# A change to a kernel

A Trainium2 kernel in raw Bass. Each change is traced through the code before it is run; then its result is given, and at the end why.

## The inputs

From the reference program:

~~~python
kernel_name = 'mk_adaln_d2_jaxref_r8_752cd1'
~~~

The reference program's inputs, by name, type and shape:

~~~text
L0_attn_x: float32 [4, 256, 256]
L0_attn_Wq: float32 [256, 2048]
L0_attn_Wk: float32 [256, 2048]
L0_attn_Wv: float32 [256, 2048]
L0_attn_Wz: float32 [256, 2048]
L0_attn_Wa: float32 [256, 16]
L0_attn_Wb: float32 [256, 16]
L0_attn_conv_q_w: float32 [2048, 4]
L0_attn_conv_k_w: float32 [2048, 4]
L0_attn_conv_v_w: float32 [2048, 4]
L0_attn_norm_w: float32 [2048]
L0_attn_Wout: float32 [2048, 256]
L0_ffn_lut: float32 [16]
L0_ffn_gate_idx: int32 [688, 256]
L0_ffn_up_idx: int32 [688, 256]
L0_ffn_down_idx: int32 [256, 688]
L0_c: float32 [4, 256]
L0_wmod: float32 [256, 1536]
L1_attn_wq_codes: float32 [256, 2048]
L1_attn_wq_scales: float32 [8, 2048]
L1_attn_bq: float32 [2048]
L1_attn_wk_codes: float32 [256, 2048]
L1_attn_wk_scales: float32 [8, 2048]
L1_attn_bk: float32 [2048]
L1_attn_wv_codes: float32 [256, 2048]
L1_attn_wv_scales: float32 [8, 2048]
L1_attn_bv: float32 [2048]
L1_attn_wo_codes: float32 [2048, 256]
L1_attn_wo_scales: float32 [64, 256]
L1_attn_bo: float32 [256]
L1_ffn_norm_w: float32 [256]
L1_ffn_gate_w: float32 [32, 256]
L1_ffn_w13: float32 [32, 256, 256]
L1_ffn_w2: float32 [32, 128, 256]
L1_ffn_shared_gate_w: float32 [256, 128]
L1_ffn_shared_up_w: float32 [256, 128]
L1_ffn_shared_down_w: float32 [128, 256]
L1_c: float32 [4, 256]
L1_wmod: float32 [256, 1536]
~~~

## The kernel

This version passes the check below. Parts that the changes do not touch are left out, as marked.

~~~python
from contextlib import ExitStack
import concourse.bass as bass
from concourse import mybir
ALU = mybir.AluOpType
ACT = mybir.ActivationFunctionType
AX = mybir.AxisListType
F32 = mybir.dt.float32
F32R = mybir.dt.float32r
I32 = mybir.dt.int32
U32 = mybir.dt.uint32
P = 128
B, S, D = 4, 256, 256
T = B * S
KC = D // P
NT = T // P
H, HD, TAPS = 16, 128, 4
PAD = TAPS - 1
BAND = T + B * PAD
INTER, LUT = 688, 16
MT = -(-INTER // P)
UPC = KC * INTER
LUTC = 2 * UPC + MT * D
LW = LUTC // (2 * H)
LTURN = LUT // 2
LPRE, LPOST = 4 * LW, 20 * LW
E, TOPK, CAP = 32, 4, 256
NE = E + 1
QKV = 3 * KC * P
EW = 3 * D
SCALE = float(HD) ** -0.5
assert LW * 2 * H == LUTC and HD == P
C_ID, C_ONE, C_INV, C_STRICT, C_MASK, C_SEAM, C_COS, C_SIN, C_IOTA, C_TOK = 0, 128, 256, 384, 512, 640, 643, 899, 1155, 1187
C_SEL = 1195
C_ALL = C_SEL + 4 * NT - 1
M_CW, M_NW, M_WBA, M_BQKV, M_BO, M_RMS, M_GW = 0, 192, 208, 272, 320, 322, 324
M_ALL = 324 + KC * E
def build(nc, a, out, b_rows, code_rows, lut_part):
    ctx = ExitStack()
    named = {}
    def sg(name):
        if name not in named:
            named[name] = ctx.enter_context(nc.semaphore(name))
        return named[name]
    def norm(tag, step, k=KC - 1):
        order = [t for t in ("n0", "r0", "n1", "n2", "n3", "n4")
                 if t not in {"mean": "r0 n4", "centred": "r0 n4", "scaled": "r0 n4", "out": "r0 n4", "sq": "r0", "var": "r0", "rows": "r0", "rows_sb": "r0"}
                 .get(step, "").split()]
        if step in ("centred", "sq", "scaled", "out"):
            return sg("norm_" + step), order.index(tag) * KC + k + 1
        return sg("norm_" + step), order.index(tag) + 1
    def sb(name, cols, dt=F32):
        return ctx.enter_context(nc.sbuf_tensor(name, [P, cols], dt))[:, :]
    def twice(name, cols):
        with nc.sbuf_tensor(name, [P, cols], F32) as t:
            plain = t[:, :]
        return plain, sb(name + "_r", cols, F32R)
    with ctx:
        psum = ctx.enter_context(nc.psum_tensor("psum", [P, 8 * 512], F32))[:, :]
        def bank(i, n=512):
            return psum[:, i * 512:i * 512 + n]
        x_t, h_t = sb("x_t", KC * T), sb("h_t", KC * T)
        cst, par_in = sb("cst", C_ALL), sb("par_in", M_ALL)
        lut_w, lut_w_r = twice("lut_w", LUTC)
        ident, ones, inv_d = cst[:, C_ID:C_ID + P], cst[:, C_ONE:C_ONE + P], cst[:, C_INV:C_INV + P]
        strict, mask, seam = cst[:, C_STRICT:C_STRICT + P], cst[:, C_MASK:C_MASK + P], cst[:, C_SEAM:C_SEAM + PAD]
        cos_t, sin_t = cst[:, C_COS:C_COS + S], cst[:, C_SIN:C_SIN + S]
        iota_e, tok_id = cst[:, C_IOTA:C_IOTA + E], cst[:, C_TOK:C_TOK + NT]
        small = sb("small", 680)
        used = [0]
        def few(n):
            v = small[:, used[0]:used[0] + n]
            used[0] += n
            assert used[0] <= 640
            return v
        mod = [few(6 * KC * B), few(6 * KC * B)]
        msgn, mabs = few(6 * KC * B), few(6 * KC * B)
        stat, rstd, neg_half = few(NT), few(NT), few(2 * NT)
        ct = [few(KC * B), few(KC * B)]
        a_tok, a_head = few(H * NT), few(NT)
        ssq_s, rqk0, rqk1 = few(2 * NT), few(2 * NT), few(2 * NT)
        rqk = [rqk0, rqk1]
        ss_all = few(H * NT)
        nmax, rsum, rinv = few(8), few(8), few(8)
        lut = few(LUT)
        a_star = few(2)
        ARENA = 24580
        arena, arena_r = twice("arena", ARENA)
        G, halves = twice("G", H * T)
        def carve(*sizes, base=0, of=arena):
            o, v = base, []
            for n in sizes:
                v.append(of[:, o:o + n])
                o += n
            assert o <= ARENA, o
            return v
        UW = B * (S + PAD)
        (uq, uk, uv, cq, ck, cv0, cv1, swq, swk, qr, kr, sqq, sqk, sz0, sz1, gate, gm, A, v_tok, rows_sb,
         wh0, wh1, lidx, lt_all, lacc) = carve(
            UW, UW, UW, T, T, T, T, T, T, T, T, T, T, T, T, BAND, BAND, BAND, T, P,
            4 * KC * P, 4 * KC * P, LW, LTURN * LW, LW)
        w0_h, w0_l = carve(3 * KC * P, 3 * KC * P, base=ARENA - 6 * KC * P, of=arena_r)
        u, c_ = {"q": uq, "k": uk, "v": uv}, {"q": cq, "k": ck}
        sw, rot, sqr = {"q": swq, "k": swk}, {"q": qr, "k": kr}, {"q": sqq, "k": sqk}
        cv, sz, wh = [cv0, cv1], [sz0, sz1], [wh0, wh1]
        lt = [lt_all[:, j * LW:j * LW + LW] for j in range(LTURN)]
        lidx_i = lidx.bitcast(I32)
        wmod = [G[:, 0:KC * 6 * D], G[:, KC * 6 * D:2 * KC * 6 * D]]
        ba_sb = G[0:2 * H, 2 * KC * 6 * D:2 * KC * 6 * D + T]
        (pre_idx, pre_tmp) = carve(LPRE, LUT * LPRE, base=5 * T)
        ln_c, ln_sq, ln_b, rb, gsb, hsb0, hsb1, post_idx, post_tmp = carve(KC * T, KC * T, T, T, T, T, T, LPOST, 2 * LPOST)
        post = [post_tmp[:, j * LPOST:j * LPOST + LPOST] for j in range(2)]
        (wout,) = carve(H * D, base=ARENA - 6 * KC * P - (LTURN + 2) * LW - 8 * KC * P)
        hsb = [hsb0, hsb1]
        QK = 2 * KC * P
        (qh0, qh1, ql0, ql1, k_h, k_l, vh0, vh1, vl0, vl1) = carve(*[T] * 10, of=arena_r)
        p0, p1 = carve(512, 512, base=10 * T)
        pt_h, pt_l = carve(4 * 512, 4 * 512, base=11 * T, of=arena_r)
        code, scl, w10, w11 = carve(QKV, QKV, QKV, QKV, base=15 * T)
        wqh0, wqh1, wql0, wql1 = carve(QK, QK, QK, QK, base=15 * T + 4 * QKV, of=arena_r)
        (wo_c,) = carve(H * D, base=15 * T + 4 * QKV + 4 * QK)
        (wo_s,) = carve(H * D, base=9 * T)
        hh_h, hh_l = lut_w_r[:, 0:KC * T], lut_w_r[:, KC * T:2 * KC * T]
        q_h, q_l, v_h, v_l = [qh0, qh1], [ql0, ql1], [vh0, vh1], [vl0, vl1]
        prob, w1, w1_h, w1_l = [p0, p1], [w10, w11], [wqh0, wqh1], [wql0, wql1]
        (xr, we0, we1, cb0, cb1, sg0, sg1, aa0, aa1, ov, code_t, oh, lg, ex, mk, eqs, pos, tot, m8, mi, mif) = carve(
            KC * T, EW, EW, T, T, T, T, T, T, T, T, NT * E, NT * E, NT * E, NT * E, NT * E, NT * E, NT * E,
            NT * 8, NT * 8, NT * 8, base=5 * T)
        we, code_b, sgl, aa = [we0, we1], [cb0, cb1], [sg0, sg1], [aa0, aa1]
        xr_h, xr_l = halves[:, 0:KC * T], halves[:, KC * T:2 * KC * T]
        aa_h = [halves[:, (2 * KC + i) * T:(2 * KC + i + 1) * T] for i in range(2)]
        aa_l = [halves[:, (2 * KC + 2 + i) * T:(2 * KC + 3 + i) * T] for i in range(2)]
        eh = [halves[:, (2 * KC + 4) * T + i * EW:(2 * KC + 4) * T + i * EW + EW] for i in range(2)]
        el = [halves[:, (2 * KC + 4) * T + (2 + i) * EW:(2 * KC + 4) * T + (3 + i) * EW] for i in range(2)]
        t_star = small[0:1, 640:640 + NE].bitcast(I32)
        def chunk(t, k):
            return t[:, k * T:(k + 1) * T]
        def by_batch(v):
            return v.rearrange("p (b s) -> p b s", b=B)
        def by_tile(v, n=P):
            return v.rearrange("p (i t) -> p i t", t=n)
        def over_cols(v, n):
            return v.unsqueeze(2).broadcast_to([P, v.shape[1], n])
        def over_tiles(v, n):
            return v.unsqueeze(1).broadcast_to([P, n, v.shape[1]])
        def modv(l, w, k, b):
            c = (w * KC + k) * B + b
            return mod[l][:, c:c + 1]
        SA, CA, GA, SB_, CB, GB = range(6)
        block = ctx.enter_context(nc.Block())
        def mean_pe(pe, tag, changed=None):
            for k in range(KC):
                if changed is not None:
                    pe.wait_ge(sg("x_new"), KC * changed + k + 1)
                for n in range(2):
                    i = nc.tensor.matmul(bank(n), inv_d, x_t[:, k * T + n * 512:k * T + n * 512 + 512],
                                         start=(k == 0), stop=(k == KC - 1))
            i.then_inc(norm(tag, "mean")[0], 1)
        def select(i):
            return cst[:, C_SEL + 2 * NT - 1 - i:C_SEL + 4 * NT - 1 - i]
        def var_pe(pe, tag):
            for k in range(KC):
                pe.wait_ge(*norm(tag, "sq", k))
                for t in range(NT):
                    i = nc.tensor.matmul(bank(2)[0:2 * NT, 0:P], select(t), ln_sq[:, k * T + t * P:k * T + t * P + P],
                                         start=(t == 0 and k == 0), stop=(t == NT - 1 and k == KC - 1))
            i.then_inc(norm(tag, "rows")[0], 1)
            pe.wait_ge(*norm(tag, "rows_sb"))
            nc.tensor.transpose(bank(3)[:, 0:2 * NT], ln_b[0:2 * NT, 0:P], ident[0:2 * NT, 0:2 * NT])\
                .then_inc(norm(tag, "var")[0], 1)
        def spread_pe(pe, tag):
            pe.wait_ge(*norm(tag, "diag"))
            for n in range(2):
                i = nc.tensor.matmul(bank(4 + n), ones, ln_b[:, n * 512:n * 512 + 512], start=True, stop=True)
            i.then_inc(norm(tag, "spread")[0], 1)
        def square_act(act, tag, src, ready):
            for k in range(KC):
                act.wait_ge(*norm(*ready, k))
                nc.scalar.activation(chunk(ln_sq, k), chunk(src, k), ACT.Square).then_inc(norm(tag, "sq")[0], 1)
        def centre_dve(dve, tag):
            dve.wait_ge(*norm(tag, "mean"))
            for k in range(KC):
                nc.vector.tensor_tensor(chunk(ln_c, k), chunk(x_t, k), psum[:, 0:T], ALU.subtract)\
                    .then_inc(norm(tag, "centred")[0], 1)
        def stat_dve(dve, tag, eps):
            dve.wait_ge(*norm(tag, "rows"))
            nc.vector.tensor_copy(ln_b[0:2 * NT, 0:P], bank(2)[0:2 * NT, 0:P]).then_inc(norm(tag, "rows_sb")[0], 1)
            dve.wait_ge(*norm(tag, "var"))
            nc.vector.tensor_scalar(stat, bank(3)[:, 0:NT], 1.0 / D, eps, ALU.mult, ALU.add).then_inc(norm(tag, "stat")[0], 1)
        def diag_dve(dve, tag):
            dve.wait_ge(*norm(tag, "rstd"))
            nc.vector.tensor_tensor(by_tile(ln_b), over_tiles(ident, NT), over_cols(rstd, P), ALU.mult)\
                .then_inc(norm(tag, "diag")[0], 1)
        def rstd_pool(pool, tag):
            pool.wait_ge(*norm(tag, "stat"))
            nc.gpsimd.tensor_tensor(rstd, stat, neg_half[:, 0:NT], ALU.pow).then_inc(norm(tag, "rstd")[0], 1)
        def modulate_dve(dve, tag, l, w_shift, w_scale):
            dve.wait_ge(*norm(tag, "spread"))
            for k in range(KC):
                nc.vector.tensor_tensor(chunk(ln_c, k), chunk(ln_c, k), psum[:, 4 * 512:4 * 512 + T], ALU.mult)\
                    .then_inc(norm(tag, "scaled")[0], 1)
            for k in range(KC):
                dve.wait_ge(*norm(tag, "scaled", k))
                for b in range(B):
                    c = slice(k * T + b * S, k * T + b * S + S)
                    i = nc.vector.tensor_scalar(h_t[:, c], ln_c[:, c], modv(l, w_scale, k, b), modv(l, w_shift, k, b),
                                                ALU.mult, ALU.add)
                i.then_inc(norm(tag, "out")[0], 1)
        def layer_norm_dve(dve, tag, l, w_shift, w_scale):
            centre_dve(dve, tag)
            stat_dve(dve, tag, 1e-5)
            diag_dve(dve, tag)
            modulate_dve(dve, tag, l, w_shift, w_scale)
        def layer_norm_pe(pe, tag, changed):
            mean_pe(pe, tag, changed)
            var_pe(pe, tag)
            spread_pe(pe, tag)
        def residual_dve(dve, done, l, w, y, k):
            for b in range(B):
                c = slice(k * T + b * S, k * T + b * S + S)
                i = nc.vector.scalar_tensor_tensor(x_t[:, c], y[:, c], modv(l, w, k, b), x_t[:, c], ALU.mult, ALU.add)
            i.then_inc(sg(done), 1)
        def post_sum(eng, ops, j, done, c):
            tail = lut_w[:, LUTC - LPOST:LUTC][:, c]
            if j > 1:
                eng.wait_ge(sg(done), j - 1)
            ops.tensor_tensor(tail, post[0][:, c] if j == 1 else tail, post[j % 2][:, c], ALU.add).then_inc(sg(done), 1)
        def slot(i):
            return psum[:, i * T:i * T + T]
        def s_block(i):
            return psum[:, 4 * 512 + i * P:4 * 512 + i * P + P]
        def s_seam(b):
            return psum[:, 4 * 512 + T + b * PAD:4 * 512 + T + b * PAD + PAD]
        def turns0(eng, turn):
            turn(0, 0, 0, (1, "next"))
            turn(1, 0, 1, (1, 2, "next"))
            with eng.Fori(1, H // 2 - 1) as i:
                turn(2 * i, i, 0, (1, 2, 3, "next"))
                turn(2 * i + 1, i, 1, (1, 2, 3, "next"))
            turn(H - 2, H // 2 - 1, 0, (1, 2, 3, "next"))
            turn(H - 1, H // 2 - 1, 1, (1, 2, 3))
            turn(H, H // 2, 0, (2, 3))
            turn(H + 1, H // 2, 1, (3,))
        def turns1(eng, turn):
            turn(0, 0, 0, (1,))
            turn(1, 0, 1, (1, 2))
            with eng.Fori(1, H // 2) as i:
                turn(2 * i, i, 0, (1, 2))
                turn(2 * i + 1, i, 1, (1, 2))
            turn(H, H // 2, 0, (2,))
        def since(h, n):
            return not isinstance(h, int) or h >= n
        def evens(h):
            return min(h + 1, H) if isinstance(h, int) else h + 1
        @block.sync
        def _(sp):
# ... lines 256 to 267 left out
            sp.wait_ge(sg("lut_pre"), LUT - 1)
            sp.dma_start(lut_part[:, 0:LPRE], pre_tmp[:, 0:LPRE]).then_inc(sg("lut_part"), 16)
            sp.wait_ge(sg("ba_sb"), 1)
            sp.dma_start(b_rows, ba_sb[0:H, :]).then_inc(sg("b_rows"), 16)
            sp.wait_ge(sg("b_rows"), 16)
            sp.wait_ge(sg("lut_part"), 16)
            def lut_out(h, hh):
                sp.wait_ge(sg("a0_lut_add"), LTURN * (h + 1))
                sp.dma_start(lut_part[:, bass.ds(LPRE + hh * LW, LW)], lacc).then_inc(sg("a0_lut_out"), 16)
            def turn(h, hh, par, ahead):
                if since(h, 1):
# ... lines 279 to 303 left out
            sp.dma_start(wout, a["w_out"]).then_inc(sg("in_wout"), 16)
            sp.dma_start(lut_w[:, 0:LUTC - LPOST], lut_part).then_inc(sg("lut_part"), 16)
            sp.wait_ge(sg("a0_gT_sb"), H)
            sp.dma_start(post_idx.bitcast(I32), a["idx_post"]).then_inc(sg("in_idx"), 16)
# ... lines 308 to 310 left out
            def load1(h):
                sp.dma_start(code, a["qkv_codes"][h]).then_inc(sg("a1_code"), 16)
                for g in range(4):
                    sp.dma_start(scl[32 * g:32 * g + 32, :], a["qkv_scales"][h][g:g + 1, :].broadcast_to([32, QKV]))\
                        .then_inc(sg("a1_code"), 16)
# ... lines 316 to 323 left out
            def load_up(e, par):
                sp.dma_start(we[par][:, 0:2 * D], a["w_moe"][e][:, 0:2 * D]).then_inc(sg(f"moe_w13_{par}"), 16)
            def load_down(e, par):
                sp.dma_start(we[par][:, 2 * D:EW], a["w_moe"][e][:, 2 * D:EW]).then_inc(sg(f"moe_w2_{par}"), 16)
            def load_code(e, par):
                sp.dma_start(code_b[par], code_rows[bass.ds(e, 1), :].broadcast_to([P, T])).then_inc(sg(f"moe_c{par}"), 16)
# ... lines 330 to 341 left out
            def load_e(e, par, ahead=True):
                sp.wait_ge(sg("moe_act"), 2 * (e - 1))
                load_code(e, par)
                sp.wait_ge(sg("moe_w2_lo"), e - 1)
                load_down(e, par)
                if ahead:
                    sp.wait_ge(sg("moe_w13_lo"), e + 1)
                    load_up(e + 2, par)
# ... lines 350 to 361 left out
            def modulation(l):
                pe.wait_ge(sg("silu_c"), 2)
                pe.wait_ge(sg(f"in_wmod{l}"), 16)
                for f in range(6 * KC):
                    for k in range(KC):
                        i = nc.tensor.matmul(bank(6 + l)[:, f * B:f * B + B],
                                             wmod[l][:, k * 6 * D + f * P:k * 6 * D + f * P + P],
                                             ct[l][:, k * B:k * B + B], start=(k == 0), stop=(k == KC - 1))
                i.then_inc(sg("mod_ps"), 1)
# ... lines 371 to 376 left out
            def by_halves(dst, w_h, w_l, x_h, x_l, start, stop):
                nc.tensor.matmul(dst, w_l, x_h, start=start, stop=False, skip_group_check=True)
                nc.tensor.matmul(dst, w_h, x_l, start=False, stop=False, skip_group_check=True)
                return nc.tensor.matmul(dst, w_h, x_h, start=False, stop=stop, skip_group_check=True)
# ... lines 381 to 392 left out
            def project(dst, w, rows, n_w=KC):
                for n in range(2):
                    for k in range(n_w):
                        i = nc.tensor.matmul(dst[0:rows, n * 512:n * 512 + 512], w(k),
                                             h_t[:, k * T + n * 512:k * T + n * 512 + 512],
                                             start=(k == 0), stop=(k == n_w - 1))
                return i
            def project_by_halves(dst, w_h, w_l, j):
                for n in range(2):
                    for k in range(KC):
                        w, c = slice((j * KC + k) * P, (j * KC + k) * P + P), slice(k * T + n * 512, k * T + n * 512 + 512)
                        i = by_halves(dst[:, n * 512:n * 512 + 512], w_h[:, w], w_l[:, w], hh_h[:, c], hh_l[:, c],
                                      k == 0, k == KC - 1)
                return i
            pe.wait_ge(sg("in_lo"), KC)
            def turn(h, hh, par, st):
                def w(j, k):
                    return wh[par][:, (j * KC + k) * P:(j * KC + k) * P + P]
# ... lines 411 to 490 left out
            def out_project(w, between=lambda: None):
                for m in range(KC):
                    for n in range(2):
                        for h in range(H):
                            i = nc.tensor.matmul(bank(2 * m + n), w[:, h * D + m * P:h * D + m * P + P],
                                                 G[:, h * T + n * 512:h * T + n * 512 + 512], start=(h == 0), stop=(h == H - 1))
                    i.then_inc(sg("attn_out"), 1)
                    if m == 0:
                        between()
# ... lines 500 to 505 left out
            def down(m):
                r = min(P, INTER - m * P)
                pe.wait_ge(sg("f_h"), m + 1)
                for o in range(KC):
                    for n in range(2):
                        i = nc.tensor.matmul(bank(4 + 2 * o + n), lut_w[0:r, 2 * UPC + m * D + o * P:2 * UPC + m * D + o * P + P],
                                             hsb[m % 2][0:r, n * 512:n * 512 + 512], start=(m == 0), stop=(m == MT - 1))
                    i.then_inc(sg("f_down"), 1)
# ... lines 514 to 529 left out
                def w(j, k):
                    return w1[par][:, (j * KC + k) * P:(j * KC + k) * P + P]
                def scores(b):
                    if b < 2:
                        if since(h, 2):
                            pe.wait_ge(sg("a1_exp"), 4 * (h - 2) + b + 3)
                    else:
                        pe.wait_ge(sg("a1_exp"), 4 * (h - 1) + b - 1)
                    for i in range(2):
                        c = slice(b * S + i * P, b * S + i * P + P)
                        m = by_halves(bank(4 + b % 2)[:, i * S:i * S + S], q_h[old][:, c], q_l[old][:, c],
                                      k_h[:, b * S:b * S + S], k_l[:, b * S:b * S + S], True, True)
                    m.then_inc(sg("a1_S"), 1)
                def turned(b):
                    pe.wait_ge(sg("a1_norm"), 4 * (h - 1) + b + 1)
                    if b >= 2 or since(h, 2):
                        pe.wait_ge(sg("a1_pt_lo"), 4 * (h - 1) + b - 1)
                    for i in range(2):
                        for j in range(2):
                            t = nc.tensor.transpose(bank(6 + b % 2)[:, j * S + i * P:j * S + i * P + P],
                                                    prob[b % 2][:, i * S + j * P:i * S + j * P + P], ident)
                    t.then_inc(sg("a1_T"), 1)
# ... lines 552 to 571 left out
                def v_tiles(ts):
                    for t in ts:
                        for k in range(KC):
                            i = nc.tensor.matmul(slot(0)[:, t * P:t * P + P], h_t[:, k * T + t * P:k * T + t * P + P],
                                                 w(2, k), start=(k == 0), stop=(k == KC - 1))
                    return i
# ... lines 578 to 610 left out
            def up_e(e, par):
                pe.wait_ge(sg("moe_w13_hi"), e + 1)
                pe.wait_ge(sg("moe_w13_lo"), e + 1)
                for j, (ready, done) in enumerate((("moe_silu", "moe_g"), ("moe_gu", "moe_u"))):
                    if since(e, 1):
                        pe.wait_ge(sg(ready), e)
                    for n in range(2):
                        for k in range(KC):
                            w, c = slice(k * D + j * P, k * D + j * P + P), slice(k * T + n * 512, k * T + n * 512 + 512)
                            i = by_halves(slot(j)[:, n * 512:n * 512 + 512], eh[par][:, w], el[par][:, w], xr_h[:, c], xr_l[:, c],
                                          k == 0, k == KC - 1)
                    i.then_inc(sg(done), 1)
# ... lines 623 to 635 left out
            def down_e(e, par, first=False, last=False):
                pe.wait_ge(sg("moe_w2_hi"), e + 1)
                pe.wait_ge(sg("moe_w2_lo"), e + 1)
                pe.wait_ge(sg("moe_hi"), e + 1)
                pe.wait_ge(sg("moe_lo"), e + 1)
                for m in range(KC):
                    for n in range(2):
                        w, c = slice(2 * D + m * P, 2 * D + m * P + P), slice(n * 512, n * 512 + 512)
                        i = by_halves(bank(4 + 2 * m + n), eh[par][:, w], el[par][:, w], aa_h[par][:, c], aa_l[par][:, c],
                                      first, last)
                    if last or m == KC - 1:
                        i.then_inc(sg("moe_down"), 1)
# ... lines 648 to 669 left out
            def upper0(h, hh, par):
                act.wait_ge(sg(f"a0_w{par}"), 16 * (hh + 1))
                nc.scalar.activation(w0_h, wh[par][:, 0:3 * KC * P], ACT.Copy).then_inc(sg("w_hi"), 1)
# ... lines 673 to 679 left out
                def cw(w, j):
                    return par_in[:, bass.ds(M_CW + (w * H + h) * TAPS + j, 1)]
# ... lines 682 to 720 left out
                        nc.scalar.activation(sqr[s], c_[s], ACT.Square).then_inc(sg("a0_sq_" + s), 1)
                    act.wait_ge(sg("a0_z"), h + 1)
                    if since(h, 2):
                        act.wait_ge(sg("a0_gT"), h - 1)
                    nc.scalar.activation(sz[par], slot(1), ACT.Silu).then_inc(sg("a0_silu_z"), 1)
                if 2 in st:
                    act.wait_ge(sg("a0_vT"), h)
                    if since(h, 2):
                        act.wait_ge(sg("a0_o"), h - 1)
                    act.wait_ge(sg("a0_rqk"), h)
                    for i in range(NT):
                        c = slice(i * P, i * P + P)
                        m = nc.scalar.activation(v_tok[:, c], slot(0)[:, c], ACT.Copy,
                                                 scale=rqk[1 - par][:, NT + i:NT + i + 1])
                    m.then_inc(sg("a0_v_tok"), 1)
                if 1 in st:
                    act.wait_ge(sg("a0_ab"), h + 1)
                    nc.scalar.activation(gate, gate, ACT.Tanh, scale=0.5).then_inc(sg("a0_tanh"), 1)
                if 2 in st:
                    act.wait_ge(sg("a0_o"), h)
                    if since(h, 2):
                        act.wait_ge(sg("a0_sqo"), h - 1)
                    for i in range(NT):
                        if i == NT // 2:
                            m.then_inc(sg("a0_sqo_lo"), 1)
                            act.wait_ge(sg("a0_g_hi"), h)
                        m = nc.scalar.activation(sqq[:, i * P:i * P + P], slot(1)[:, i * P:i * P + P], ACT.Square, scale=rqk[1 - par][:, i:i + 1],
                                                 accum_out=ss_all[:, bass.ds((h - 1) * NT + i, 1)])
                    m.then_inc(sg("a0_sqo"), 1)
            turns0(act, turn)
            act.wait_ge(*norm("r0", "spread"))
            nc.scalar.activation(rb, psum[:, 4 * 512:4 * 512 + T], ACT.Copy).then_inc(sg("rms_sb"), 1)
            square_act(act, "n1", ln_c, ("n1", "centred"))
            for m in range(MT):
                r = min(P, INTER - m * P)
                act.wait_ge(sg("f_g"), m + 1)
                if m:
                    act.wait_ge(sg("f_h"), m)
                nc.scalar.activation(gsb[0:r, :], slot(0)[0:r, :], ACT.Silu).then_inc(sg("f_silu"), 1)
            square_act(act, "n2", ln_c, ("n2", "centred"))
            def turn1(h, hh, par, st):
                old = 1 - par
                def expo(b):
                    n = 4 * (h - 1) + b
                    act.wait_ge(sg("a1_nmax"), n + 1)
                    if b >= 2:
                        act.wait_ge(sg("a1_T"), n - 1)
                    elif since(h, 2):
                        act.wait_ge(sg("a1_T"), n - 1)
                    for i in range(2):
                        e = nc.scalar.activation(prob[b % 2][:, i * S:i * S + S], bank(4 + b % 2)[:, i * S:i * S + S], ACT.Exp,
                                                 bias=nmax[:, 2 * b + i:2 * b + i + 1], scale=SCALE,
                                                 accum_out=rsum[:, 2 * b + i:2 * b + i + 1])
                    e.then_inc(sg("a1_exp"), 1)
                def pt_upper(b):
                    act.wait_ge(sg("a1_T"), 4 * (h - 1) + b + 1)
                    nc.scalar.activation(pt_h[:, b * 512:b * 512 + 512], bank(6 + b % 2), ACT.Copy).then_inc(sg("a1_pt_hi"), 1)
                if 1 in st:
                    act.wait_ge(sg("a1_wmul"), h + 1)
                    nc.scalar.activation(w1_h[par], w1[par][:, 0:QK], ACT.Copy).then_inc(sg("w_hi"), 1)
                if 2 in st:
                    expo(0)
                    expo(1)
                if 1 in st:
                    act.wait_ge(sg("a1_q"), h + 1)
                    nc.scalar.activation(q_h[par], slot(0), ACT.Identity, bias=par_in[:, bass.ds(M_BQKV + h, 1)])\
                        .then_inc(sg("a1_hi"), 1)
                if 2 in st:
                    pt_upper(0)
                    expo(2)
                    pt_upper(1)
                    expo(3)
                if 1 in st:
                    act.wait_ge(sg("a1_k"), h + 1)
                    nc.scalar.activation(k_h, slot(1), ACT.Identity, bias=par_in[:, bass.ds(M_BQKV + H + h, 1)])\
                        .then_inc(sg("a1_hi"), 1)
                if 2 in st:
                    pt_upper(2)
                    pt_upper(3)
                if 1 in st:
                    act.wait_ge(sg("a1_v"), h + 1)
                    nc.scalar.activation(v_h[par], slot(0), ACT.Copy).then_inc(sg("a1_hi"), 1)
            for k in range(KC):
                act.wait_ge(*norm("n2", "out", k))
                nc.scalar.activation(chunk(hh_h, k), chunk(h_t, k), ACT.Copy).then_inc(sg("in_hi"), 1)
            turns1(act, turn1)
            square_act(act, "n3", ln_c, ("n3", "centred"))
            square_act(act, "n4", h_t, ("n3", "out"))
            def upper_13(e, par, hh):
                act.wait_ge(sg(f"moe_w13_{par}"), 16 * (hh + 1))
                if since(e, 2):
                    act.wait_ge(sg("moe_u"), e - 1)
                nc.scalar.activation(eh[par][:, 0:2 * D], we[par][:, 0:2 * D], ACT.Copy).then_inc(sg("moe_w13_hi"), 1)
            act.wait_ge(sg("attn_out"), 2 * KC)
            upper_13(0, 0, 0)
            upper_13(1, 1, 0)
            act.wait_ge(sg("xr"), 1)
            nc.scalar.activation(xr_h, xr, ACT.Copy).then_inc(sg("in_hi"), 1)
            act.wait_ge(sg("moe_shifted"), 1)
            nc.scalar.activation(ex, lg, ACT.Exp).then_inc(sg("moe_exp"), 1)
            act.wait_ge(sg("moe_codeT_ps"), 1)
            act.wait_ge(sg("pool_set"), 4)
            nc.scalar.activation(code_t[0:E, :], psum[0:E, 4 * 512:4 * 512 + T], ACT.Copy).then_inc(sg("moe_codeT"), 1)
            def expert(e, par, hh, ahead=True):
                act.wait_ge(sg("moe_g"), e + 1)
                if since(e, 2):
                    act.wait_ge(sg("moe_gu"), e - 1)
                nc.scalar.activation(sgl[par], slot(0), ACT.Silu).then_inc(sg("moe_silu"), 1)
                act.wait_ge(sg(f"moe_w2_{par}"), 16 * (hh + 1))
                if since(e, 2):
                    act.wait_ge(sg("moe_down"), e - 1)
                nc.scalar.activation(eh[par][:, 2 * D:EW], we[par][:, 2 * D:EW], ACT.Copy).then_inc(sg("moe_w2_hi"), 1)
                act.wait_ge(sg("moe_act"), 2 * (e + 1))
                nc.scalar.activation(aa_h[par], aa[par], ACT.Copy).then_inc(sg("moe_hi"), 1)
                if ahead:
                    upper_13(e + 2, par, hh + 1)
            expert(0, 0, 0)
            expert(1, 1, 0)
            with act.Fori(1, NE // 2 - 1) as i:
                expert(2 * i, 0, i)
                expert(2 * i + 1, 1, i)
            expert(NE - 3, 0, NE // 2 - 1)
            expert(NE - 2, 1, NE // 2 - 1, ahead=False)
            expert(NE - 1, 0, NE // 2, ahead=False)
        @block.vector
        def _(dve):
            def modulation(l):
                dve.wait_ge(sg("mod_ps"), l + 1)
                n = KC * B
                done = sg("mod")
                nc.vector.tensor_copy(mod[l], bank(6 + l)[:, 0:6 * n]).then_inc(done, 1)
                dve.wait_ge(done, 4 * l + 1)
                for w in (CA, CB):
                    nc.vector.tensor_scalar(mod[l][:, w * n:w * n + n], mod[l][:, w * n:w * n + n], 1.0, None, ALU.add)
                for w in (GA, GB):
                    g = slice(w * n, w * n + n)
                    nc.vector.tensor_scalar(msgn[:, g], mod[l][:, g], 0.0, 2.0, ALU.is_ge, ALU.mult)
                    i = nc.vector.tensor_scalar(mabs[:, g], mod[l][:, g], -1.0, 0.25, ALU.mult, ALU.max)
                i.then_inc(done, 1)
                dve.wait_ge(done, 4 * l + 2)
                for w in (GA, GB):
                    g = slice(w * n, w * n + n)
                    i = nc.vector.tensor_tensor(mabs[:, g], mabs[:, g], mod[l][:, g], ALU.max)
                i.then_inc(done, 1)
                dve.wait_ge(done, 4 * l + 3)
                for w in (GA, GB):
                    g = slice(w * n, w * n + n)
                    i = nc.vector.scalar_tensor_tensor(mod[l][:, g], msgn[:, g], -1.0, mabs[:, g], ALU.add, ALU.mult)
                i.then_inc(done, 1)
                dve.wait_ge(done, 4 * l + 4)
            dve.wait_ge(sg("in_x"), 32)
            centre_dve(dve, "n0")
            modulation(0)
            stat_dve(dve, "n0", 1e-5)
            diag_dve(dve, "n0")
            dve.wait_ge(sg("in_par"), 32)
            dve.wait_ge(sg("in_idx"), 16)
            for j in range(LUT):
                nc.vector.tensor_scalar(pre_tmp[:, j * LPRE:j * LPRE + LPRE], pre_idx.bitcast(I32), float(j), lut[:, j:j + 1],
                                        ALU.is_equal, ALU.mult).then_inc(sg("lut_tmp"), 1)
            modulate_dve(dve, "n0", 0, SA, CA)
            for k in range(KC):
                dve.wait_ge(sg("in_hi"), k + 1)
                nc.vector.tensor_tensor(chunk(hh_l, k), chunk(h_t, k), chunk(hh_h, k).bitcast(F32), ALU.subtract)\
                    .then_inc(sg("in_lo"), 1)
            modulation(1)
            dve.wait_ge(sg("ba_ps"), 2)
            nc.vector.tensor_copy(a_tok.rearrange("p (h i) -> p h i", i=NT),
                                  bank(6)[:, 0:NT * 2 * H].rearrange("p (i c) -> p c i", c=2 * H)[:, H:2 * H, :])\
                .then_inc(sg("a_sb"), 1)
            dve.wait_ge(sg("in_par"), 32)
            def turn(h, hh, par, st):
                def conv(w, s, dst):
                    dve.wait_ge(sg("a0_tap_" + s), h + 1)
                    for j in range(1, TAPS):
                        if j > 1:
                            dve.wait_ge(sg("a0_conv_" + s), 3 * h + j - 1)
                        nc.vector.scalar_tensor_tensor(by_batch(dst), by_batch(u[s])[:, :, j:j + S],
                                                       par_in[:, bass.ds(M_CW + (w * H + h) * TAPS + j, 1)],
                                                       by_batch(dst), ALU.mult, ALU.add).then_inc(sg("a0_conv_" + s), 1)
                def rope(s, n):
                    dve.wait_ge(sg("a0_rs_" + s), n)
                    nc.vector.tensor_tensor(rot[s], rot[s], sw[s], ALU.add).then_inc(sg("a0_rope_" + s), 1)
                def look(js):
                    for j in js:
                        if j == 0 and par == 0:
                            dve.wait_ge(sg("a0_idx"), 16 * (hh + 1))
                        if j == 0 and since(h, 1):
                            dve.wait_ge(sg("a0_lut_add"), LTURN * h)
                        n = par * LTURN + j
                        nc.vector.tensor_scalar(lt[j], lidx_i, float(n), lut[:, n:n + 1], ALU.is_equal, ALU.mult)\
                            .then_inc(sg("a0_lut_tmp"), 1)
                def seams(t):
                    return t[:, T:BAND].rearrange("p (b j) -> p b j", j=PAD)
                if 2 in st:
                    dve.wait_ge(sg("a0_tanh"), h)
                    nc.vector.scalar_tensor_tensor(by_tile(gm[:, 0:T]), by_tile(gate[:, 0:T]), 1.0, over_tiles(mask, NT),
                                                   ALU.add, ALU.mult)
                    nc.vector.scalar_tensor_tensor(seams(gm), seams(gate), 1.0, over_tiles(seam, B), ALU.add, ALU.mult)\
                        .then_inc(sg("a0_gm"), 1)
                if 1 in st:
                    conv(0, "q", cq)
                if 2 in st:
                    rope("k", h)
                    dve.wait_ge(sg("a0_ssqT"), h)
                    if since(h, 2):
                        dve.wait_ge(sg("a0_rqk"), h - 1)
                    nc.vector.tensor_scalar(ssq_s, bank(7)[:, P:P + 2 * NT], 1e-24, None, ALU.max).then_inc(sg("a0_ssq_s"), 1)
                if 1 in st:
                    look(range(0, LTURN // 2))
                    conv(1, "k", ck)
                if 2 in st:
                    dve.wait_ge(sg("a0_S"), h)
                    dve.wait_ge(sg("a0_gm"), h)
                    if since(h, 2):
                        dve.wait_ge(sg("a0_o"), h - 1)
                    nc.vector.tensor_tensor(A, psum[:, 4 * 512:4 * 512 + BAND], gm, ALU.mult).then_inc(sg("a0_A"), 1)
                if 1 in st:
                    conv(2, "v", cv[par])
                    rope("q", h + 1)
                    look(range(LTURN // 2, LTURN))
                    dve.wait_ge(sg("a0_ssq"), h + 1)
                    if since(h, 1):
                        dve.wait_ge(sg("a0_ssqT"), h)
                    nc.vector.tensor_copy(rows_sb[0:2 * NT, :], bank(7)[0:2 * NT, 0:P]).then_inc(sg("a0_rows_sb"), 1)
                if 2 in st:
                    dve.wait_ge(sg("a0_o"), h)
                    dve.wait_ge(sg("a0_silu_z"), h)
                    for n in range(NT):
                        i = (n + NT // 2) % NT
                        if n == NT // 2:
                            m.then_inc(sg("a0_g_hi"), 1)
                            dve.wait_ge(sg("a0_sqo_lo"), h)
                        c = slice(i * P, i * P + P)
                        m = nc.vector.scalar_tensor_tensor(sz[1 - par][:, c], slot(1)[:, c], rqk[1 - par][:, i:i + 1],
                                                           sz[1 - par][:, c], ALU.mult, ALU.mult)
                    m.then_inc(sg("a0_g"), 1)
            turns0(dve, turn)
            dve.wait_ge(sg("a0_sqo"), H)
            nc.vector.tensor_reduce(stat, ss_all.rearrange("p (h i) -> p i h", i=NT), AX.X, ALU.add).then_inc(sg("rms_sum"), 1)
            dve.wait_ge(sg("rms_sum"), 1)
            nc.vector.tensor_scalar(stat, stat, 1.0 / (H * HD), 1e-6, ALU.mult, ALU.add).then_inc(norm("r0", "stat")[0], 1)
            diag_dve(dve, "r0")
            dve.wait_ge(sg("in_idx"), 32)
            for j in range(LUT):
                if j >= len(post):
                    dve.wait_ge(sg("lut_post_pool"), max(1, j - len(post)))
                    dve.wait_ge(sg("lut_post_dve"), max(1, j - len(post)))
                nc.vector.tensor_scalar(post[j % 2], post_idx.bitcast(I32), float(j), lut[:, j:j + 1],
                                        ALU.is_equal, ALU.mult).then_inc(sg("lut_tmp"), 1)
                if j:
                    dve.wait_ge(sg("lut_tmp"), LUT + j + 1)
                    post_sum(dve, nc.vector, j, "lut_post_dve", slice(0, LPOST // 2))
            for k in range(KC):
                dve.wait_ge(sg("attn_out"), k + 1)
                if k == 0:
                    dve.wait_ge(sg("rms_sb"), 1)
                nc.vector.tensor_tensor(chunk(ln_c, k), slot(k), rb, ALU.mult).then_inc(sg("y"), 1)
                dve.wait_ge(sg("y"), k + 1)
                residual_dve(dve, "x_new", 0, GA, ln_c, k)
            dve.wait_ge(sg("x_new"), KC)
            layer_norm_dve(dve, "n1", 0, SB_, CB)
            for m in range(MT):
                r = min(P, INTER - m * P)
                dve.wait_ge(sg("f_u"), m + 1)
                dve.wait_ge(sg("f_silu"), m + 1)
                if m >= 2:
                    dve.wait_ge(sg("f_down"), KC * (m - 1))
                nc.vector.tensor_tensor(hsb[m % 2][0:r, :], slot(1)[0:r, :], gsb[0:r, :], ALU.mult).then_inc(sg("f_h"), 1)
            for k in range(KC):
                dve.wait_ge(sg("f_down"), KC * (MT - 1) + k + 1)
                residual_dve(dve, "x_new", 0, GB, psum[:, 4 * 512:8 * 512], k)
            dve.wait_ge(sg("x_new"), 2 * KC)
            layer_norm_dve(dve, "n2", 1, SA, CA)
            for k in range(KC):
                dve.wait_ge(sg("in_hi"), KC + k + 1)
                nc.vector.tensor_tensor(chunk(hh_l, k), chunk(h_t, k), chunk(hh_h, k).bitcast(F32), ALU.subtract)\
                    .then_inc(sg("in_lo"), 1)
            def turn1(h, hh, par, st):
                old = 1 - par
                def peak(b):
                    n = 4 * (h - 1) + b
                    m = nmax[:, 2 * b:2 * b + 2]
                    dve.wait_ge(sg("a1_S"), n + 1)
                    nc.vector.tensor_reduce(m, by_tile(bank(4 + b % 2), S), AX.X, ALU.max).then_inc(sg("a1_max"), 1)
                    dve.wait_ge(sg("a1_max"), n + 1)
                    nc.vector.tensor_scalar(m, m, -SCALE, None, ALU.mult).then_inc(sg("a1_nmax"), 1)
                def normed(b):
                    n = 4 * (h - 1) + b
                    dve.wait_ge(sg("a1_exp"), n + 1)
                    nc.vector.reciprocal(rinv[:, 2 * b:2 * b + 2], rsum[:, 2 * b:2 * b + 2]).then_inc(sg("a1_rinv"), 1)
                    dve.wait_ge(sg("a1_rinv"), n + 1)
                    for i in range(2):
                        p = prob[b % 2][:, i * S:i * S + S]
                        m = nc.vector.tensor_scalar(p, p, rinv[:, 2 * b + i:2 * b + i + 1], None, ALU.mult)
                    m.then_inc(sg("a1_norm"), 1)
                def lower(n, dst, src, upper, bias=None):
                    dve.wait_ge(sg("a1_hi"), 3 * h + n)
                    if bias is None:
                        m = nc.vector.tensor_tensor(dst, src, upper.bitcast(F32), ALU.subtract)
                    else:
                        m = nc.vector.scalar_tensor_tensor(dst, src, par_in[:, bass.ds(M_BQKV + bias, 1)], upper.bitcast(F32),
                                                           ALU.add, ALU.subtract)
                    m.then_inc(sg("a1_lo"), 1)
                def pt_lower(b):
                    c = slice(b * 512, b * 512 + 512)
                    dve.wait_ge(sg("a1_pt_hi"), 4 * (h - 1) + b + 1)
                    nc.vector.tensor_tensor(pt_l[:, c], bank(6 + b % 2), pt_h[:, c].bitcast(F32), ALU.subtract)\
                        .then_inc(sg("a1_pt_lo"), 1)
                if 2 in st:
                    peak(0)
                    peak(1)
                    normed(0)
                    normed(1)
                if 1 in st:
                    lower(1, q_l[par], slot(0), q_h[par], h)
                if 2 in st:
                    peak(2)
                    pt_lower(0)
                    peak(3)
                    normed(2)
                    pt_lower(1)
                    normed(3)
                if 1 in st:
                    lower(2, k_l, slot(1), k_h, H + h)
                if 2 in st:
                    pt_lower(2)
                    pt_lower(3)
                if 1 in st:
                    lower(3, v_l[par], slot(0), v_h[par])
                if 2 in st:
                    dve.wait_ge(sg("a1_o"), h)
                    nc.vector.tensor_scalar(G[:, bass.ds((h - 1) * T, T)], slot(1), par_in[:, bass.ds(M_BQKV + 2 * H + h - 1, 1)],
                                            None, ALU.add).then_inc(sg("a1_o_sb"), 1)
            turns1(dve, turn1)
            for k in range(KC):
                dve.wait_ge(sg("attn_out"), KC + k + 1)
                nc.vector.tensor_scalar(chunk(ln_c, k), slot(k), par_in[:, M_BO + k:M_BO + k + 1], None, ALU.add)\
                    .then_inc(sg("y"), 1)
                dve.wait_ge(sg("y"), KC + k + 1)
                residual_dve(dve, "x_new", 1, GA, ln_c, k)
            dve.wait_ge(sg("x_new"), 3 * KC)
            layer_norm_dve(dve, "n3", 1, SB_, CB)
            stat_dve(dve, "n4", 1e-6)
            diag_dve(dve, "n4")
            dve.wait_ge(*norm("n4", "spread"))
            for k in range(KC):
                i = nc.vector.scalar_tensor_tensor(chunk(xr, k), chunk(h_t, k), par_in[:, M_RMS + k:M_RMS + k + 1],
                                                   psum[:, 4 * 512:4 * 512 + T], ALU.mult, ALU.mult)
            i.then_inc(sg("xr"), 1)
            link, step = sg("moe_link"), [0]
            def done(ins):
                step[0] += 1
                ins.then_inc(link, 1)
                dve.wait_ge(link, step[0])
            v3 = {"lg": by_tile(lg, E), "ex": by_tile(ex, E), "mk": by_tile(mk, E), "eq": by_tile(eqs, E), "pos": by_tile(pos, E)}
            mx, sm = m8[:, 0:NT], m8[:, NT:2 * NT]
            dve.wait_ge(sg("moe_logits"), 1)
            done(nc.vector.tensor_reduce(mx, by_tile(bank(4, NT * E), E), AX.X, ALU.max))
            nc.vector.tensor_tensor(v3["lg"], by_tile(bank(4, NT * E), E), over_cols(mx, E), ALU.subtract)\
                .then_inc(sg("moe_shifted"), 1)
            dve.wait_ge(sg("moe_exp"), 1)
            done(nc.vector.tensor_reduce(sm, v3["ex"], AX.X, ALU.add))
            done(nc.vector.reciprocal(sm, sm))
            done(nc.vector.tensor_tensor(v3["ex"], v3["ex"], over_cols(sm, E), ALU.mult))
            for t in range(NT):
                i = nc.vector.max(m8[:, t * 8:t * 8 + 8], ex[:, t * E:t * E + E])
            done(i)
            for t in range(NT):
                i = nc.vector.max_index(mi.bitcast(U32)[:, t * 8:t * 8 + 8], m8[:, t * 8:t * 8 + 8], ex[:, t * E:t * E + E])
            done(i)
            done(nc.vector.tensor_copy(mif, mi.bitcast(U32)))
            for j in range(TOPK):
                dst = v3["mk"] if j == 0 else v3["eq"]
                done(nc.vector.tensor_tensor(dst, over_tiles(iota_e, NT), over_cols(by_tile(mif, 8)[:, :, j], E), ALU.is_equal))
                if j:
                    done(nc.vector.tensor_tensor(mk, mk, eqs, ALU.add))
            nc.vector.tensor_scalar(tot, mk, 1.0, None, ALU.mult).then_inc(sg("moe_mask"), 1)
            done(nc.vector.tensor_tensor(ex, ex, mk, ALU.mult))
            done(nc.vector.tensor_reduce(sm, v3["ex"], AX.X, ALU.add))
            done(nc.vector.reciprocal(sm, sm))
            done(nc.vector.tensor_tensor(v3["ex"], v3["ex"], over_cols(sm, E), ALU.mult))
            dve.wait_ge(sg("moe_count"), 1)
            done(nc.vector.tensor_copy(tot, bank(6, NT * E)))
            for t in range(1, NT - 1):
                done(nc.vector.tensor_tensor(tot[:, t * E:t * E + E], tot[:, t * E:t * E + E], tot[:, (t - 1) * E:t * E], ALU.add))
            nc.vector.tensor_copy(pos[:, 0:E], bank(5)[:, 0:E])
            done(nc.vector.tensor_tensor(pos[:, E:NT * E], bank(5)[:, E:NT * E], tot[:, 0:(NT - 1) * E], ALU.add))
            nc.vector.scalar_tensor_tensor(oh, pos, float(CAP - 1), mk, ALU.is_equal, ALU.mult).then_inc(sg("moe_oh"), 1)
            done(nc.vector.tensor_scalar(eqs, pos, float(CAP), -2.0, ALU.is_ge, ALU.mult))
            nc.vector.scalar_tensor_tensor(ex, eqs, 1.0, ex, ALU.add, ALU.mult).then_inc(sg("moe_code"), 1)
            dve.wait_ge(sg("pool_set"), 2)
            dve.wait_ge(sg("moe_star_ps"), 1)
            done(nc.vector.tensor_copy(t_star[:, 0:E], bank(7)[0:1, 0:E]))
            nc.vector.tensor_scalar(m8, m8, 1.0, None, ALU.mult).then_inc(sg("moe_star"), 1)
            def expert(e, par, hh):
                dve.wait_ge(sg("moe_u"), e + 1)
                dve.wait_ge(sg("moe_silu"), e + 1)
                dve.wait_ge(sg(f"moe_c{par}"), 16 * (hh + 1))
                if since(e, 2):
                    dve.wait_ge(sg("moe_lo"), e - 1)
                nc.vector.tensor_tensor(aa[par], slot(1), sgl[par], ALU.mult).then_inc(sg("moe_gu"), 1)
                star = dve.value_load(t_star[0:1, bass.ds(e, 1)], min_val=0, max_val=T - 1)
                dve.wait_ge(sg("moe_gu"), e + 1)
# ... lines 1125 to 1143 left out
        def _(pool):
# ... lines 1145 to 1147 left out
            def lower0(h, par):
                pool.wait_ge(sg("w_hi"), h + 1)
                nc.gpsimd.tensor_tensor(w0_l, wh[par][:, 0:3 * KC * P], w0_h.bitcast(F32), ALU.subtract)\
                    .then_inc(sg("w_lo"), 1)
            lower0(0, 0)
            rstd_pool(pool, "n0")
            for j in range(1, LUT):
                pool.wait_ge(sg("lut_tmp"), j + 1)
                if j > 1:
                    pool.wait_ge(sg("lut_pre"), j - 1)
                nc.gpsimd.tensor_tensor(pre_tmp[:, 0:LPRE], pre_tmp[:, 0:LPRE],
                                        pre_tmp[:, j * LPRE:j * LPRE + LPRE], ALU.add).then_inc(sg("lut_pre"), 1)
            pool.wait_ge(sg("lut_part"), 16)
            pool.wait_ge(*norm("n0", "out"))
# ... lines 1162 to 1168 left out
                def blocks(t):
                    return by_tile(t[:, 0:T])
                def seams(t):
                    return t[:, T:BAND].rearrange("p (b j) -> p b j", j=PAD)
                def add(js):
                    for j in js:
                        if j == 0 and par == 0:
                            continue
                        pool.wait_ge(sg("a0_lut_tmp"), LTURN * h + j + 1)
                        if j == 1 and par == 0:
                            if since(h, 1):
                                pool.wait_ge(sg("a0_lut_out"), 16 * hh)
                            nc.gpsimd.tensor_tensor(lacc, lt[0], lt[1], ALU.add).then_inc(sg("a0_lut_add"), 2)
                        else:
                            pool.wait_ge(sg("a0_lut_add"), LTURN * h + j)
                            nc.gpsimd.tensor_tensor(lacc, lacc, lt[j], ALU.add).then_inc(sg("a0_lut_add"), 1)
# ... lines 1185 to 1187 left out
                    def cosines(s):
                        pool.wait_ge(sg("a0_conv_" + s), 3 * h + 3)
                        if since(h, 1):
                            pool.wait_ge(sg("a0_S"), h)
                        nc.gpsimd.tensor_tensor(by_batch(rot[s]), by_batch(c_[s]), over_tiles(cos_t, B), ALU.mult)\
                            .then_inc(sg("a0_rc_" + s), 1)
                    def sines(s):
                        pool.wait_ge(sg("a0_sw_" + s), 32 * (h + 1))
                        nc.gpsimd.tensor_tensor(by_batch(sw[s]), by_batch(sw[s]), over_tiles(sin_t, B), ALU.mult)\
                            .then_inc(sg("a0_rs_" + s), 1)
# ... lines 1198 to 1221 left out
            for j in range(1, LUT):
                pool.wait_ge(sg("lut_tmp"), LUT + j + 1)
                post_sum(pool, nc.gpsimd, j, "lut_post_pool", slice(LPOST // 2, LPOST))
            rstd_pool(pool, "n1")
            def weights(h, par):
                pool.wait_ge(sg("a1_code"), 80 * (h + 1))
                if since(h, 2):
                    pool.wait_ge(sg("a1_v"), h - 1)
                nc.gpsimd.tensor_tensor(w1[par], code, scl, ALU.mult).then_inc(sg("a1_wmul"), 1)
            def weights_lower(h, par):
                pool.wait_ge(sg("w_hi"), H + h + 1)
                nc.gpsimd.tensor_tensor(w1_l[par], w1[par][:, 0:QK], w1_h[par].bitcast(F32), ALU.subtract)\
                    .then_inc(sg("w_lo"), 1)
# ... lines 1235 to 1250 left out
            def lower_13(e, par):
                pool.wait_ge(sg("moe_w13_hi"), e + 1)
                if since(e, 2):
                    pool.wait_ge(sg("moe_u"), e - 1)
                nc.gpsimd.tensor_tensor(el[par][:, 0:2 * D], we[par][:, 0:2 * D], eh[par][:, 0:2 * D].bitcast(F32), ALU.subtract)\
                    .then_inc(sg("moe_w13_lo"), 1)
            def lower(e, par, ahead=True):
                pool.wait_ge(sg("moe_w2_hi"), e + 1)
                if since(e, 2):
                    pool.wait_ge(sg("moe_down"), e - 1)
                nc.gpsimd.tensor_tensor(el[par][:, 2 * D:EW], we[par][:, 2 * D:EW], eh[par][:, 2 * D:EW].bitcast(F32),
                                        ALU.subtract).then_inc(sg("moe_w2_lo"), 1)
                pool.wait_ge(sg("moe_hi"), e + 1)
                nc.gpsimd.tensor_tensor(aa_l[par], aa[par], aa_h[par].bitcast(F32), ALU.subtract).then_inc(sg("moe_lo"), 1)
                if ahead:
                    lower_13(e + 2, par)
# ... lines 1267 to 1278 left out
def kernel(**inputs):
# ... lines 1280 to 1283 left out
    def rows(w):
        return np.ascontiguousarray(w.reshape(-1, P, w.shape[1]).transpose(1, 0, 2)).reshape(P, -1)
    def heads(ws):
        return np.ascontiguousarray(np.stack([w.reshape(KC, P, H, HD) for w in ws]).transpose(3, 2, 0, 1, 4)).reshape(H, P, -1)
    def per_head(v):
        return v.reshape(H, P).T
# ... lines 1290 to 1295 left out
    cst = np.concatenate([
# ... lines 1297 to 1299 left out
        np.tile(np.arange(E), (P, 1)), d_[:, None] + P * np.arange(NT)[None, :],
        np.tile(np.arange(4 * NT - 1) == 2 * NT - 1, (P, 1))], axis=1).astype(f)
# ... lines 1302 to 1313 left out
    arrays = {
# ... lines 1315 to 1323 left out
        "lut": x["L0_ffn_lut"].reshape(1, LUT),
        "idx_pre": idx[:, 0:LPRE], "idx_post": idx[:, LUTC - LPOST:],
        "idx": idx[:, LPRE:LUTC - LPOST].reshape(P, H // 2, LW).transpose(1, 0, 2),
        "w_qkvz": heads([x[f"L0_attn_W{j}"] for j in "qkvz"]),
        "w_out": rows(x["L0_attn_Wout"]),
# ... lines 1329 to 1336 left out
    aps = {k: nc.dram_tensor("in_" + k, v.shape, mybir.dt.from_np(v.dtype), kind="ExternalInput").ap() for k, v in arrays.items()}
    out = nc.dram_tensor("out_0", (P, KC * T), F32, kind="ExternalOutput").ap()
    b_rows = nc.dram_tensor("b_rows", (H, T), F32, kind="Internal").ap()
    code_rows = nc.dram_tensor("code_rows", (NE, T), F32, kind="Internal").ap()
    lut_part = nc.dram_tensor("lut_part", (P, LUTC - LPOST), F32, kind="Internal").ap()
# ... lines 1342 to 1346 left out
~~~

## The check

Each version is built for the chip and then run in the instruction-level simulator with its race detector on. The run must end, and the outputs must be finite and agree with the reference within bounds. A version can fail by a data race, a semaphore race, a deadlock, NaN or inf, wrong values, a read of memory that it has not written, or a refusal by the build. The simulator fills memory that was never written with NaN and refuses most reads of bytes that still belong to an earlier tile.

## Change 1, to the kernel above

~~~diff
--- before.py
+++ after.py
@@ -22,7 +22,7 @@
 LUTC = 2 * UPC + MT * D
 LW = LUTC // (2 * H)
 LTURN = LUT // 2
-LPRE, LPOST = 4 * LW, 20 * LW
+LPRE, LPOST = 6 * LW, 18 * LW
 E, TOPK, CAP = 32, 4, 256
 NE = E + 1
 QKV = 3 * KC * P
@@ -918,10 +918,11 @@
                                                    ALU.add, ALU.mult)
                     nc.vector.scalar_tensor_tensor(seams(gm), seams(gate), 1.0, over_tiles(seam, B), ALU.add, ALU.mult)\
                         .then_inc(sg("a0_gm"), 1)
+                if 2 in st:
+                    rope("k", h)
                 if 1 in st:
                     conv(0, "q", cq)
                 if 2 in st:
-                    rope("k", h)
                     dve.wait_ge(sg("a0_ssqT"), h)
                     if since(h, 2):
                         dve.wait_ge(sg("a0_rqk"), h - 1)
~~~

### Trace

1. Hunk 1: `LPRE, LPOST = 6 * LW, 18 * LW`. It touches `pre_idx`, `pre_tmp`, `post_idx`, `post_tmp`, the `lut_part` shape, the `lut_w` split and the host `idx` slices. Hunk 2: `rope("k", h)` moves ahead of `conv(0, "q", cq)` on VectorE. It touches `kr`, `swk`, `a0_rs_k` and `a0_rope_k`.

2. Sizes. `UPC = 2*688 = 1376`, `LUTC = 2752 + 1536 = 4288`, `LW = 134`. `LPRE` goes from 536 to 804 and `LPOST` from 2680 to 2412. The middle is 4288-804-2412 = 1072 = 8*134, so `reshape(P, H // 2, LW)` holds. `lut_out` writes at 804 + hh*134: hh=0 gives 804..938, hh=4 gives 1340..1474, hh=7 gives 1742..1876. `lut_part` has 4288-2412 = 1876 columns, all of them written. This closes exactly.

3. Arena room. `carve(LPRE, LUT * LPRE, base=5 * T)` takes 17*804 = 13668 from 5120, ending at 18788, below 24580. `post_idx` is 9216..11628 and `post_tmp` 11628..16452; it ended at 17256 before. `wout` starts at 24580-1536-1340-2048 = 19656, above both. The shared arena does not grow.

4. Does the larger pre area cover something live? The old end was 14232. The new part covers the rest of `sz0` (to 14372), `sz1` (14372..15396), `gate` (to 16432), `gm` (to 17468), `A` (to 18504) and `v_tok` columns 0..284. `rows_sb` (19528), `wh0` (19656), `lidx` (21704) and `w0_h` (23044) lie above it. The layer norm buffers end at 5120.

5. Can a turn write these while the LUT adds still read them? SP runs `sp.wait_ge(sg("lut_part"), 16)` before its turns, and that DMA follows `lut_pre` at 15, so all adds are complete. Pool has the same wait before its turns. `gm` needs `a0_tanh`, which needs `a0_ab`. `A` needs `a0_S` and `a0_gm`, and `a0_S` for a head needs its rope, hence `a0_rs_k` from a Pool turn. `v_tok` needs `a0_vT` and `a0_rqk`, stage-2 work. Apart from ScalarE's in-place Tanh, the writers of `gate` and `a0_ab` are among the left-out lines of `turn`, so that link is not fully visible; an SP or Pool writer in its turn is covered by the waits above.

6. `sz0` and `sz1`: ACT writes them at `a0_z` 1 and 2. The old area already reached `sz0` up to 14232 with its last two products, and `cv0` with `pre_idx` and the first product. The PE and ACT waits protecting head 0 are left out. For head 1, `a0_z` 2 comes in PE's second turn; the lower halves for that turn come from `lower0`, on Pool after its `lut_part` wait. No printed line leaves the new columns exposed.

7. Does the post area meet a late reader? It is a subset of the former range, and its DMA follows `a0_gT_sb` H. Columns 11628..11896, inside `sqq`, change from DMA to VectorE writes, after `in_idx` 32 and `a0_sqo` H. The two sums cover 0..1206 and 1206..2412, so the `lut_w` tail 1876..4288 is full.

8. `lut_w` columns 1608..1876 are now filled by the `lut_part` DMA. The old DMA already overwrote both 1024-column chunks of `hh_h` (0..1608), so the readers to outlast are the same. The boundary remains inside the up weights (1376..2752). PE's FFN waits are left out; the two parts keep their semaphores `lut_part` and `lut_post_*`.

9. Hunk 2: does the earlier wait form a cycle? At turn 1, `rope("k", 1)` waits `a0_rs_k >= 1`. `sines` uses `32 * (h + 1)`, so head 0's increment belongs to Pool turn 0. Its `cosines("k")` needs `a0_conv_k` 3, made in VectorE turn 0. At turn 8 the wait is 8, needing Pool turn 7, `a0_sw_k` 256 and `a0_conv_k` 24, from VectorE turn 7. `conv(0, "q")` of head 8 makes `a0_conv_q` 25..27; Pool turn 7 asks only 24. At turn 16 only stage 2 runs, in the old order. The SP order of the swap DMAs is left out; the printed waits show no cycle.

10. Does moving rope lose an ordering? `conv(0, "q")` waits only `a0_tap_q` and `a0_conv_q` and touches `cq` and `uq`; rope touches `kr` and `swk`. The rope wait on `a0_rs_k` travels with it. `kr` is not rewritten until `cosines("k")` after `a0_S`. The two operations share no bytes, and their operands start at partition 0.

11. No fault is shown. The riskiest access is the longer `pre_tmp` over `gate`, `gm` and `A`, closed by SP's and Pool's `lut_part` waits. The residual risks are an unseen writer of `gate` or an unseen SP dependency. The forecast is a pass.

Verdict before the run: it passes the check (chance of passing: 82 in 100).

### Result

The version passed the check.

## Why change 1 passed

A near version failed with a data race:

~~~text
RaceCondition: Single-core race (core 0)
WRITE(arena) without proper synchronization with prior op WRITE(arena) that updates a0_w1 to 16, but this WRITE only waited on a0_w1 >= 0. The prior op is SDMA packets on HWDGE queue of SP (qSPDynamicHW) engines 0,1,2,3,4,5,6,7,8,9,10,11,12,13,14,15 (#11 on engine 0).
Prior Instruction I-63 :  SP DMACopy out=[dt.float32@arena_set+20680:[[24580, 128], [1, 1024]]] in=[dt.float32@in_w_qkvz_set+131072:[[1024, 128], [1, 1024]]] queue=qSPDynamicHW mode=Copy oob_is_err=True cce_op=AluOpType.bypass single_packet=False ant_dge_precooked=True  update:S[a0_w1]+=16
[cut]
~~~

From that version to this one:

~~~diff
--- before.py
+++ after.py
@@ -23,5 +23,5 @@
 LW = LUTC // (2 * H)
 LTURN = LUT // 2
-LPRE, LPOST = 8 * LW, 16 * LW
+LPRE, LPOST = 6 * LW, 18 * LW
 E, TOPK, CAP = 32, 4, 256
 NE = E + 1
~~~

The easiest break is the upper end of the early LUT scratch, set by `carve(LPRE, LUT * LPRE, base=5 * T)`. Counting the main carve, `wh0` is 19656..20680 and `wh1` 20680..21704. With `LPRE, LPOST = 6 * LW, 18 * LW`, `LPRE` is 804 and the scratch ends at 5120 + 17*804 = 18788, which is 868 columns below `wh0`.

In the near version `LPRE` is 1072, so `pre_tmp` runs 6192..23344, across both weight buffers. I-63 is the load into `arena_set+20680`, 1024 columns, that raises `a0_w1` to 16: the load of `wh1`. The other write is not named. It is likely the VectorE product j=13, at 20128..21200, since that loop has no wait on `a0_w1`.

Product j=12 (19056..20128) already meets `wh0`, but VectorE follows that load through `upper0`, `lower0(0, 0)`, `rstd_pool(pool, "n0")` and `diag_dve`. Its overwrite would be ordered. It covers `wh0` columns 0..472, which `upper0` and `lower0(0, 0)` have already read by then, so whether it does harm rests on left-out PE lines (not run). The rule comes from the message and the code: an engine's write to bytes that an earlier SP DMA writes needs an ordering wait. Here the columns are disjoint. The moved rope keeps its wait on `a0_rs_k`.

On a chip. No chip run of this version is shown, and a pass in the simulator leaves that open.

The trace in hindsight. The forecast was right. Step 4 decided it: the new end is 18788 and "`wh0` (19656)" lies above it, confirmed by recount. Step 8 is false in "overwrote both 1024-column chunks of `hh_h` (0..1608)": `hh_h` is 0..2048, so the old DMA covered the first chunk and only 584 columns of the second; the new one covers 852 of it. Step 11 names `gate`, `gm` and `A` as the riskiest access, while the near run fails at `wh1`. Steps 5, 6, 8 and 9 rested partly on left-out lines of the turns, the FFN waits and the SP order. The pass settles those doubts for the checker only.

To carry over. When a constant scales a scratch area by 17 and that area is laid over another carve, compute its new end against the first buffer that a DMA fills early, not just against the arena size.
